# A change to a kernel

A Trainium2 kernel in raw Bass. Each change is traced through the code before it is run; then its result is given, and at the end why.

## The inputs

The reference program's inputs, by name, type and shape:

~~~text
x: float32 [4, 64, 256, 256]
L0_conv_kw1: float32 [1, 1, 8, 8, 2]
L0_conv_kw2: float32 [1, 1, 8, 8, 2]
L0_conv_qw1: float32 [1, 1, 8, 8, 2]
L0_conv_qw2: float32 [1, 1, 8, 8, 2]
L0_conv_vw1: float32 [1, 1, 8, 8, 2]
L0_conv_vw2: float32 [1, 1, 8, 8, 2]
L0_conv_mix_w1: float32 [1, 1, 32, 32, 2]
L0_conv_mix_w2: float32 [1, 1, 32, 32, 2]
L0_conv_mix_bias: float32 [1]
L0_conv_mix_skip_w: float32 [1, 1]
L0_conv_mix_skip_b: float32 [1]
L0_conv_mix_norm_w: float32 [1]
L0_conv_mix_norm_b: float32 [1]
L0_conv_norm1_w: float32 [1]
L0_conv_norm1_b: float32 [1]
L0_conv_an_w: float32 [1]
L0_conv_an_b: float32 [1]
L0_conv_norm2_w: float32 [1]
L0_conv_norm2_b: float32 [1]
L0_conv_mon_w: float32 [1]
L0_conv_mon_b: float32 [1]
~~~

## The kernel

This version passes the check below. Parts that the changes do not touch are left out, as marked.

~~~python
import numpy as np
from contextlib import ExitStack
import concourse.bass as bass
from concourse import mybir
B, IMGS, H, W = 4, 64, 256, 256
GROUPS, GW = 32, 8
HC = WC = 2
NU, NV = 64, 32
LU, LV = 17, 8
LOW = LU * LV
U0 = 8
PAIRS, QUADS, NG = IMGS // 2, IMGS // 4, IMGS // 8
TABLES = 17
LAG = 3
RING = 4
# ... lines 16 to 23 stand in the diff
SCALARS = 9
SC_N1W, SC_N1B, SC_AW, SC_N2W, SC_K, SC_MW, SC_OW, SC_AB, SC_OB = range(SCALARS)
U_ORDER = np.concatenate([np.arange(-8, 9), np.arange(9, 32), np.arange(-32, -8)])
def place(image):
    return 4 * (image // 4) + 2 * (image % 2) + image // 2 % 2
def tables():
    p = np.arange(128)
    u = U_ORDER
    ang = lambda a, b: 2 * np.pi * ((np.outer(a, b)) % 256) / 256
    fwd = np.zeros((128, HC, 2, NU))
    for a in range(HC):
        h = 2 * p + a
        fwd[:, a, 0], fwd[:, a, 1] = np.cos(ang(h, u)), np.sin(ang(h, u))
    gw = np.zeros((128, WC, 2, 2, NV))
    for c in range(WC):
        w = c * 128 + p
        co, si = np.cos(ang(w, np.arange(NV))), np.sin(ang(w, np.arange(NV)))
        gw[:, c, 0, 0], gw[:, c, 0, 1] = co, -si
        gw[:, c, 1, 0], gw[:, c, 1, 1] = -si, -co
# ... lines 43 to 45 left out
    v, w = np.arange(NV), np.arange(W)
    both = np.where(v == 0, 1, 2)[:, None]
    inv_w = np.tile(np.concatenate([both * np.cos(ang(v, w)), -both * np.sin(ang(v, w))]), (2, 1))
    stand = np.arange(IMGS)
    group_of = (p[:, None] // GW == np.arange(16)[None, :])
    side = (stand[:, None] // 2 % 2 == p[None, :] // 64)
    pair = (2 * (stand[:, None] // 4) + stand[:, None] % 2 == np.arange(PAIRS)[None, :])
    rows = np.stack([p % 64 != NV, p % 64 == 0, -1.0 * (p % 64 == NV), p % 64 != U0, p < 64, p >= 64]
# ... lines 54 to 56 left out
    turn = np.zeros((2, 2, NV, 2, 2, NV))
    for v in range(NV):
# ... lines 59 to 62 left out
    return {"t_fwd": f(fwd), "t_w": f(gw), "t_inv_h": f(inv_h), "t_inv_w": f(inv_w),
            "t_group": f(group_of), "t_eye": f(np.eye(IMGS)), "t_side": f(side), "t_pair": f(pair),
            "t_mirror": f(mirror), "t_turn": f(turn), "t_rows": f(rows), "t_sel": f(p[:, None] % GROUPS == np.arange(GROUPS)[None, :])}
def spectral_block(nc, x, mix_re, mix_im, mix_mirror, low_w, low_mix, scalars,
# ... lines 67 to 73 left out
    with ctx:
# ... lines 75 to 79 left out
        Y = sb("Y", [128, WC, 2, IMGS, NU])
        SQ = sb("SQ", [128, RING, HC * W])
        T = sb("T", [128, 4, W])
        QP = sb("QP", [128, QRING, GROUPS])
        FWD = sb("FWD", [128, HC, 128])
        GWT = sb("GWT", [128, WC, 2, 2, NV])
        GWR = sb("GWR", [128, WC, 2, 2, NV])
        TURN = sb("TURN", [128, 128])
        INVH = sb("INVH", [128, 2, H])
        INVW = sb("INVW", [128, W])
# ... lines 90 to 95 left out
        SEL = sb("SEL", [128, GROUPS])
# ... lines 97 to 102 left out
        MIX = sb("MIX", [128, 2, NV])
        OMEGA = sb("OMEGA", [128, NV])
# ... lines 105 to 108 left out
        ALPHA = sb("ALPHA", [128, 2, 8, GROUPS])
        STA = sb("STA", [IMGS, 64])
        MR = sb("MR", [128, 6, GROUPS])
# ... lines 112 to 115 left out
        S = Y[:, 0, 0, :, :].rearrange("p (q t j) n -> p q t j n", t=2, j=2)
# ... lines 117 to 130 left out
        late = Y[0:IMGS, 1, 1, :, :].rearrange("p i u -> p (i u)")
        A, MA, D = (low3(late[:, 64 * i:64 * i + 2 * LOW], 2) for i in (16, 24, 32))
        EI = late[:, 64 * 32 + 2 * LOW:64 * 32 + 2 * LOW + IMGS]
# ... lines 134 to 140 left out
        MRE, MIM, MMIR = af[:, 0:NV], af[:, NV:2 * NV], af[:, 2 * NV:2 * NV + 2]
# ... lines 142 to 147 left out
        psY = [bank(f"psY{i}") for i in range(2)]
# ... lines 149 to 151 left out
        psM = [psY[0], psY[1], psP[2]]
# ... lines 153 to 167 left out
        y_kept = sem("y_kept")
# ... lines 169 to 171 left out
        link = sem("link")
# ... lines 173 to 201 left out
        energy_part = sem("energy_part")
# ... lines 203 to 209 left out
        coef_spread = sem("coef_spread")
        scl_kept = sem("scl_kept")
        c2_kept = sem("c2_kept")
        low_mixed = sem("low_mixed")
        d_made = sem("d_made")
# ... lines 215 to 219 left out
        vector_alpha = sem("vector_alpha")
        x_scaled = sem("x_scaled")
        t_made = sem("t_made")
        t_kept = sem("t_kept")
        synth_made = sem("synth_made")
        out_made = sem("out_made")
        def by_vector(b, i):
            return b == B - 1 and i % 4 == 3 and i >= 16
        def scaled_by_pool(b, n):
            return 64 * b + n - (max(n // 4 - 4, 0) if b == B - 1 else 0)
        def second(b):
            return LAG if b < B - 1 else 1
        def out_bank(b, n):
            return (psP + [psB])[n % 4]
        def second_bank(b):
            return psY[1] if b < B - 1 else psY[0]
        def coef_bank(b, part):
            return second_bank(b) if part else psT[1]
        def low_bank(b, part):
# ... lines 239 to 245 stand in the diff
            return AHEADf[n // 4][:, n % 4, :] if nb and n < AHEAD else Xf[:, n, :]
        def image_in(nb, n):
            return (ahead_in[n // 4], 16 * nb) if nb and n < AHEAD else (loaded(n), 16 * nb + 16)
        def loaded(n):
            return load_first[n // 2] if n % 2 == 0 and n // 2 in HALVED else load_done[n // 2]
        def over(ap, dims):
            return bass.AP(ap.tensor, ap.offset, [list(ap.ap[0])] + dims)
        x_v = x.rearrange("b c (p a) w -> b p c (a w)", a=HC)
        out_v = out.rearrange("b c (p a) w -> b p c (a w)", a=HC)
        block = ctx.enter_context(nc.Block())
        @block.sync
        def _(sp):
            def load_images(nb, n0, n1, done):
                sp.dma_start(Xf[:, n0:n1, :], x_v[nb, :, n0:n1, :]).then_inc(done, 16)
            def store_images(b, n0, n1, done):
                sp.wait_ge(out_made, 64 * b + n1)
                sp.dma_start(out_v[b, :, n0:n1, :], Xf[:, n0:n1, :]).then_inc(done, 16)
            def load(nb, q):
                if q in HALVED:
# ... lines 265 to 284 left out
            small = [(GWT[:, :, :, :, :].rearrange("p a b n v -> p (a b n v)"), t_w), (flat(INVH[:, :, :]), t_inv_h),
                     (INVW[:, :], t_inv_w), (GROUP[:, :], t_group), (EYE[:, :], t_eye), (SEL[:, :], t_sel),
# ... lines 287 to 294 left out
            def batch(b, more):
                if more:
                    sp.wait_ge(products, 8 * b + 5)
                    sp.dma_start(AHEADf[0], x_v[b + 1, :, 0:4, :]).then_inc(ahead_in[0], 16)
                    sp.wait_ge(energy_part, 10 * b + 8)
                    sp.dma_start(AHEADf[1], x_v[b + 1, :, 4:8, :]).then_inc(ahead_in[1], 16)
                for q in range(PAIRS):
                    store(b, q)
                    if more and q > AHEAD // 2:
                        reload(b + 1, q - 1)
                if more:
# ... lines 306 to 308 left out
            for b in range(B):
                batch(b, b < B - 1)
            for q in range(PAIRS):
                sp.wait_ge(store_done[q], 16 * B)
            for q in HALVED:
                sp.wait_ge(store_first[q], 16 * B)
        @block.tensor
        def _(pe):
            mm = nc.tensor.matmul
            def forward(nb, p):
                if not (isinstance(nb, int) and nb == 0 and p < 2):
                    pe.wait_ge(y_kept, 32 * nb + p - 1)
                for i in range(2):
                    pe.wait_ge(*image_in(nb, 2 * p + i))
                    for c in range(WC):
                        for a in range(HC):
                            last = mm(psY[p % 2][:, (2 * i + c) * 128:(2 * i + c + 1) * 128],
# ... lines 326 to 328 left out
            def add_squares(nb, k):
                if nb:
                    pe.wait_ge(t_kept, 32 * (nb - 1) + min(2 * (k + LAG + 1) + 2, 32))
# ... lines 332 to 334 left out
            def raw_modes(b, m, steps):
                for step in steps:
                    c, k = step // 2, step % 2
                    for t in range(2):
                        last = mm(psR[m % 2][64 * t:64 * t + 64, :], GWR[:, c, k, :, :].rearrange("p r v -> p (r v)"),
                                  Y[:, c, k, 16 * m + 8 * t:16 * m + 8 * t + 8, :],
                                  start=step == 0, stop=step == 3)
                    if step == 3:
                        last.then_inc(raw_made, 1)
            def turn_modes(b, m):
# ... lines 345 to 347 left out
                for pair in range(4):
                    for t in range(2):
                        rows = slice(64 * t, 64 * t + 64)
                        last = mm(over(psM[(2 * m + t) % 3][:, 64 * pair:64 * pair + 1], [[256, 2], [1, 64]]),
# ... lines 352 to 354 left out
            def inverse_h(b, q):
                for n, (q0, q1) in enumerate(PIECES):
                    if q == q0:
                        pe.wait_ge(s_ready, 3 * b + n + 1)
                if q:
                    pe.wait_ge(t_kept, 32 * b + 2 * q)
                for part in range(2):
                    for h in range(2):
                        rows = slice(64 * h, 64 * (h + 1))
                        last = mm(psT[h][:, 0:H],
                                  S[rows, q, part, :, :].rearrange("p j n -> p (j n)"),
                                  INVH[rows, part, :], start=part == 0, stop=part == 1)
                last.then_inc(t_made, 1)
            def inverse_w(b, s):
                pe.wait_ge(t_kept, 32 * b + s + 1)
                if s == 1:
                    pe.wait_ge(d_added, 6 * b + 4)
                if s > 1:
                    pe.wait_ge(out_made, 64 * b + 2 * s - 2)
                for a in range(HC):
                    for i in range(2):
                        rows = slice(64 * i, 64 * (i + 1))
                        last = mm(out_bank(b, 2 * s + i)[:, W * a:W * (a + 1)], T[rows, s % 4, 128 * a:128 * (a + 1)],
                                  INVW[rows, :], start=True, stop=True)
# ... lines 379 to 385 stand in the diff
                pe.wait_ge(coef_made, 2 * b + part + 1)
                mm(coef_bank(b, part)[:, 320:416], SIDE[:, :], RC, start=True, stop=True)
                mm(coef_bank(b, part)[:, 416:480], ONES[0:IMGS, :], E2, start=True, stop=True).then_inc(coef_spread, 1)
# ... lines 389 to 394 stand in the diff
                        col = LV * r + v
                        for h in range(2):
                            last = mm(low_bank(b, part)[64 * h:64 * h + LU, col:16 * (j1 - j0):16], vals, EI[:, 2 * j0 + h:2 * j1:2],
                                      start=True, stop=True)
                last.then_inc(d_turned, 1)
            def warm(n):
                for _ in range(n):
                    mm(psZ[0][:, 0:256], ONES[:, :], FWD[:, :, :].rearrange("p a n -> p (a n)"), start=True, stop=True)
            def attend(b):
                warm(WARM[0])
                pe.wait_ge(totals_in, b + 1)
                mm(psTot[:, 0:64], ONES[:, :], TOT, start=True, stop=True).then_inc(totals_made, 1)
                for c in range(WC):
                    mm(psSta[0:IMGS, 16 * c:16 * (c + 1)], Y[:, c, 0, :, U0], GROUP[:, :], start=True, stop=True)
                pe.wait_ge(pad_made, b + 1)
                mm(psSta[0:IMGS, 32:64], PAD, SEL[:, :], start=True, stop=True).then_inc(sums_made, 1)
                warm(WARM[1])
                pe.wait_ge(scaled_w, 4 * b + 2)
# ... lines 413 to 422 left out
                raw_modes(b, 0, (0,))
# ... lines 424 to 428 left out
                raw_modes(b, 0, (1, 2, 3))
                raw_modes(b, 1, (0,))
                pe.wait_ge(qk_ready, b + 1)
                for n in range(8):
                    o, size = (72, 64) if n // 4 else (0, 72)
                    src = QKV[:, (n % 4) // 2, n % 2, o:o + size]
                    last = nc.tensor.transpose(psQ[0:size, 64 * n:64 * (n + 1)], src, EYE[:, :])
                last.then_inc(qk_turned, 1)
                turn_modes(b, 0)
                pe.wait_ge(qk_kept, 2 * b + 2)
                for n in range(4):
                    size, q, k = ((72, n, 2 + n), (64, 2 + n, 4 + n))[n // 2]
                    last = mm(psB[0:IMGS, 256:320], QT[0:size, q, :], QT[0:size, k, :], start=n == 0, stop=n == 3)
                last.then_inc(logits_made, 1)
                raw_modes(b, 1, (1,))
                pe.wait_ge(probs_made, b + 1)
                nc.tensor.transpose(psB[0:IMGS, 320:384], PR[:, 0, :], EYE[:, :]).then_inc(probs_turned, 1)
                pe.wait_ge(probs_kept, b + 1)
                mm(psA[0:IMGS, 0:2 * LOW], PR[:, 1, :], QKV[:, 2, :, :].rearrange("p r n -> p (r n)"),
                   start=True, stop=True).then_inc(att_made, 1)
                raw_modes(b, 1, (2, 3))
                raw_modes(b, 2, (0,))
# ... lines 451 to 463 stand in the diff
                    if new:
                        if u == LAG:
                            pe.wait_ge(mode_weighted, 8 * b + 8)
# ... lines 467 to 475 stand in the diff
                        add_squares(b + 1, u - LAG - 1)
                    if u < QUADS:
# ... lines 478 to 492 stand in the diff
            for n in range(6):
                mm(psZ[0][:, 0:128], ONES[:, :], ONES[:, :], start=True, stop=True)
            pe.wait_ge(fwd_in, 16)
            for k in range(QUADS):
                forward(0, 2 * k)
                forward(0, 2 * k + 1)
                if k:
                    add_squares(0, k - 1)
            pe.wait_ge(tables_in, 16 * TABLES)
            add_squares(0, QUADS - 1)
            pe.wait_ge(setup_done, 1)
            for b in range(B):
                attend(b)
                produce(b, b < B - 1)
        @block.scalar
        def _(act):
            def keep_y(nb, p):
                act.wait_ge(y_made, 32 * nb + p + 1)
                i0 = place(2 * p)
                nc.scalar.activation(Y[:, :, :, i0:i0 + 3:2, :].rearrange("p c k i u -> p i (c k) u"),
                                     psY[p % 2][:, :].rearrange("p (i n u) -> p i n u", i=2, u=NU), ACT.Copy)\
                    .then_inc(y_kept, 1)
# ... lines 515 to 519 left out
            def keep_raw(b, m):
                act.wait_ge(raw_made, 4 * b + m + 1)
                nc.scalar.activation(raw_of(m), psR[m % 2][:, :], ACT.Copy).then_inc(raw_kept, 1)
            def mode_powers(b, g):
                act.wait_ge(modes_made, 8 * b + g + 1)
                nc.scalar.activation(pow_of(g), psM[g % 3][:, 0:256].rearrange("p (j n) -> p j n", j=4),
                                     ACT.Square).then_inc(powers, 1)
            def turn(q0, q1, v1):
                nc.scalar.activation(S[:, q0:q1, 1, :, 0:v1], S[:, q0:q1, 0, :, NV:NV + v1], ACT.Copy)
                return nc.scalar.activation(S[:, q0:q1, 1, :, NV:NV + v1], S[:, q0:q1, 0, :, 0:v1], ACT.Copy, scale=-1.0)
            def turn_group(b, g):
                act.wait_ge(products, 8 * b + g + 1)
                turn(2 * g, 2 * g + 2, NV).then_inc(turned, 1)
            def keep_t(b, p):
                if p in (0, 4 * SPLIT):
                    act.wait_ge(scl_kept, 4 * b + (2 if p == 0 else 4))
                act.wait_ge(t_made, 16 * b + p // 2 + 1)
                if p >= 4:
                    act.wait_ge(synth_made, 64 * b + 2 * p - 6)
                nc.scalar.activation(T[:, p % 4, :], psT[p % 2][:, 0:H], ACT.Identity,
                                     bias=BIA[:, p:p + 1], scale=SCL[:, p:p + 1]).then_inc(t_kept, 1)
            def vector_alphas(b, part):
                if part == 0:
                    act.wait_ge(mode_weighted, 8 * b + 8)
# ... lines 544 to 550 stand in the diff
            def add_one(b, g):
                act.wait_ge(alpha_made, 8 * b + g + 1)
                al = ALPHA[:, g % 2, :, :].rearrange("p i g -> p (i g)")
                nc.scalar.activation(al, al, ACT.Identity, bias=ONES[:, 0:1], scale=1.0).then_inc(one_added, 1)
            def root(b, part):
                act.wait_ge(var_made, 2 * b + part + 1)
                nc.scalar.activation(IM[:, 29:30], IM[:, 28:29], ACT.Sqrt).then_inc(root_made, 1)
            def low_piece(b, n):
                act.wait_ge(d_added, 6 * b + 2 * n + 2)
                turn(*PIECES[n], LV).then_inc(s_ready, 1)
            def attend(b):
                act.wait_ge(gvar_made, b + 1)
                nc.scalar.activation(MR[:, 4, :], MR[:, 3, :], ACT.Sqrt).then_inc(groot_made, 1)
                act.wait_ge(z_raw, 2 * b + 1)
                nc.scalar.activation(ZT.rearrange("p (n i) -> p n i", n=8),
                                     psZ[0][:, :].rearrange("p (i n) -> p n i", n=8), ACT.Copy).then_inc(z_kept, 1)
                act.wait_ge(z_raw, 2 * b + 2)
                nc.scalar.activation(ZT0, psZ[1][0:64, 0:IMGS], ACT.Copy).then_inc(z_kept, 1)
                act.wait_ge(ivar_made, 3 * b + 1)
                nc.scalar.activation(IM[:, 5:6], IM[:, 4:5], ACT.Sqrt).then_inc(iroot_made, 1)
                nc.scalar.activation(IM[:, 21:22], IM[:, 20:21], ACT.Exp)
                keep_raw(b, 0)
                act.wait_ge(qk_turned, b + 1)
                for n in range(2):
                    size = (72, 64)[n]
# ... lines 576 to 621 stand in the diff
                    if 0 < u < QUADS:
# ... lines 623 to 645 stand in the diff
                square(0, 2 * p + 1)
                keep_y(0, p)
            for b in range(B):
                attend(b)
                produce(b, b < B - 1)
        @block.gpsimd
        def _(pool):
            P = nc.gpsimd
            n_table = [0]
            def setup(ins):
                ins.then_inc(setup_pool, 1)
                n_table[0] += 1
                pool.wait_ge(setup_pool, n_table[0])
            def table(out, a, s1, s2, op0, op1=None):
                return P.tensor_scalar(out, a, s1, s2, op0) if op1 is None else \
                    P.tensor_scalar(out, a, s1, s2, op0, op1)
            def scalar_tables():
                k, mw = SC[:, SC_K:SC_K + 1], SC[:, SC_MW:SC_MW + 1]
                setup(P.tensor_tensor(KK[:, 0:1], mw, SC[:, SC_OW:SC_OW + 1], MUL))
# ... lines 665 to 671 left out
            def mixer_tables():
# ... lines 673 to 683 left out
                setup(P.tensor_copy(w3[:, 1:NV], MRE[:, 1:NV]))
# ... lines 685 to 721 left out
            def weigh(b, g):
                pool.wait_ge(powers, 8 * b + g + 1)
                v = pow_of(g).rearrange("p j (r v) -> p j r v", r=2)
                P.tensor_tensor(v, v, over(OMEGA[:, 0:1], [[0, 4], [0, 2], [1, NV]]), MUL).then_inc(powers_weighted, 1)
            def add_products(b, g):
                pool.wait_ge(mode_weighted, 8 * b + g + 1)
                w = weighted_of(g)
                P.tensor_tensor(S[:, 2 * g:2 * g + 2, 0, :, :].rearrange("p q j n -> p q (j n)"),
                                w[:, 0, :].rearrange("p (q n) -> p q n", q=2),
                                w[:, 1, :].rearrange("p (q n) -> p q n", q=2), ADD).then_inc(products, 1)
            def mix_low(b):
                d2 = TMP[:, 1, :, :]
                low_w = lambda r: over(LM[:, r, 0:1], [[0, 2], [1, LOW]])
                pool.wait_ge(att_kept, b + 1)
                pool.wait_ge(raw_made, 4 * b + 2)
                P.tensor_tensor(MA, ATT, low_w(0), MUL).then_inc(low_mixed, 1)
                P.tensor_tensor(d2, ATT[:, ::-1, :], low_w(1), MUL).then_inc(low_mixed, 1)
                P.tensor_copy(A, ATT).then_inc(low_mixed, 1)
                pool.wait_ge(low_mixed, 5 * b + 3)
                for r, op in enumerate((SUB, ADD)):
                    P.tensor_tensor(MA[:, r, :], MA[:, r, :], d2[:, r, :], op).then_inc(low_mixed, 1)
            def alphas(b, g):
                if g in (0, SPLIT):
                    pool.wait_ge(c2_kept, 2 * b + 1 + (g > 0))
                P.tensor_tensor(ALPHA[:, g % 2, :, :], over(MR[:, 5, 0:1], [[0, 8], [1, GROUPS]]),
                                over(C2[:, 8 * g:8 * g + 1], [[1, 8], [0, GROUPS]]), MUL).then_inc(alpha_made, 1)
            def scale_x(b, i):
                if b and i < AHEAD:
                    pool.wait_ge(loaded(i), 16 * b + 16)
                v = X[:, i, :, :].rearrange("p a (g j) -> p a g j", j=GW)
# ... lines 752 to 771 stand in the diff
                        if i == 8 * g and g < NG - 1:
                            if b or g:
                                pool.wait_ge(x_scaled, scaled_by_pool(b, 8 * g))
                            alphas(b, g + 1)
                        if i == 4 * LAG + 12 and b < B - 1:
                            pool.wait_ge(coef_made, 2 * b + 2)
                        if i in behind:
                            weigh(b, behind[i])
                            add_products(b, behind[i])
                        if not by_vector(b, i):
                            scale_x(b, i)
            pool.wait_ge(setup_vec, 3)
            pool.wait_ge(tables_in, 16 * TABLES)
            scalar_tables()
            mixer_tables()
            low_tables()
            for b in range(B):
                batch(b)
        @block.vector
        def _(dve):
# ... lines 792 to 824 left out
            def sum_squares(nb, p):
# ... lines 826 to 828 left out
                for n in (2 * p, 2 * p + 1):
                    dve.wait_ge(squared, 64 * nb + n + 1)
                    V.tensor_reduce(QP[:, 4 * (k % 2) + place(n) % 4, :],
                                    SQ[:, n % RING, :].rearrange("p (a g j) -> p g a j", a=HC, j=GW),
                                    AX.XY, ADD).then_inc(q_summed, 1)
            def weigh_modes(b, g):
                dve.wait_ge(powers, 8 * b + g + 1)
                tt(weighted_of(g).rearrange("p t (n v) -> p t n v", v=NV),
                   psM[g % 3][:, :].rearrange("p (t n v) -> p t n v", t=2, v=NV),
                   over(MIX[:, 0, 0:1], [[NV, 2], [0, 8], [1, NV]]), MUL).then_inc(mode_weighted, 1)
            def fold_powers(b, g):
                dve.wait_ge(powers_weighted, 8 * b + g + 1)
                V.tensor_reduce(FP[:, 4 * g:4 * g + 4], pow_of(g), AX.X, ADD).then_inc(energy_part, 1)
            def attend(b):
                dve.wait_ge(y_kept, 32 * b + 32)
# ... lines 844 to 849 left out
                tt(PAD.rearrange("p (k i) -> p k i", i=4), over(psS[:, 0:1], [[1, 16], [0, 4]]),
                   over(ROWS[:, 6:7], [[0, 16], [1, 4]]), MUL).then_inc(pad_made, 1)
                dve.wait_ge(totals_made, b + 1)
                n_g = 1.0 / (IMGS * H * GW)
                m, q, v, ve, rt, r = (MR[:, n, :] for n in (0, 1, 2, 3, 4, 5))
                step(ts(MR[:, 0:2, :].rearrange("p n g -> p (n g)"), psTot[:, 0:64], n_g, None, MUL))
# ... lines 856 to 860 left out
                step(tt(OWN.rearrange("p (n c g) -> p n c g", n=2, c=WC),
                        over(MR[:, 0, 0:1], [[5 * GROUPS, 2], [16, WC], [1, 16]]),
                        over(GROUP[:, 0:1], [[0, 2], [0, WC], [1, 16]]), MUL))
# ... lines 864 to 876 left out
                mr, rr = MR[0:IMGS, 0, 0:32], MR[0:IMGS, 5, 0:32]
                step(ts(t[0], mr, float(H * GW), None, MUL))
# ... lines 879 to 905 left out
                def weights(n0, n1):
                    n, dst, t = n1 - n0, QKV[:, n0:n1, :, :], TMP[:, 0:n1 - n0, :, :]
                    do(tt(dst, over(LW[:, n0, 0, 0:1], [[2 * LOW, n], [0, 2], [1, LOW]]),
                          over(AT[:, 1, 0:1], [[0, n], [LOW, 2], [1, LOW]]), MUL))
                    do(tt(t, over(LW[:, n0, 1, 0:1], [[2 * LOW, n], [0, 2], [1, LOW]]),
                          over(AT[:, 0, 0:1], [[0, n], [LOW, 2], [1, LOW]]), MUL))
                    wait_link()
                    return tt(dst, dst, t, ADD)
                weights(0, 2).then_inc(qk_ready, 1)
                dve.wait_ge(qk_ready, b + 1)
                do(weights(2, 3))
                dve.wait_ge(logits_made, b + 1)
                step(V.tensor_reduce(im(7), psB[0:IMGS, 256:320], AX.X, ALU.max))
                ts(im(8), im(7), -LOGIT_SCALE, None, MUL).then_inc(max_made, 1)
                do(ts(XL2, XL.rearrange("p r n -> p (r n)"), 2.0, None, MUL))
                dve.wait_ge(exp_made, b + 1)
                step(V.reciprocal(im(10), im(9)))
                ts(PR[:, 0, :], PR[:, 0, :], im(10), None, MUL).then_inc(probs_made, 1)
                do(tt(XO, XL, over(OLOW[:, 0:1], [[0, 2], [1, LOW]]), MUL))
                dve.wait_ge(probs_turned, b + 1)
# ... lines 926 to 933 stand in the diff
                dve.wait_ge(att_kept, b + 1)
                wait_link()
                do(dot(DUMP, ATT, low3(XL2, 2), 2.0, im(15)))
                dve.wait_ge(iroot_made, 3 * b + 2)
                step(V.reciprocal(im(13), im(5)))
                step(ts(im(13), im(13), sc(SC_AW), None, MUL))
                step(stt(im(14), im(11), im(13), im(15), MUL, ADD))
                step(stt(im(14), im(14), im(13), im(2), MUL, ADD))
                ts(im(4), im(14), 0.0, EPS, ALU.max, ADD).then_inc(ivar_made, 1)
                do(ts(im(17), im(14), 0.0, kk(1), ALU.max, MUL))
                do(dot(DUMP, ATT, XO, 2.0, im(27)))
                do(dot(QKV[:, 1, :, :], QKV[:, 0, :, :], over(OLOW[:, 0:1], [[0, 2], [1, LOW]]), 1.0, im(30)))
                wait_link()
                step(stt(im(30), im(30), im(13), im(27), MUL, ADD))
                step(stt(im(30), im(30), im(13), im(26), MUL, ADD))
                do(ts(im(30), im(30), im(17), None, ADD))
                dve.wait_ge(iroot_made, 3 * b + 3)
                step(V.reciprocal(im(16), im(22)))
                do(ts(im(23), im(16), kk(2), None, MUL))
# ... lines 953 to 962 stand in the diff
                weigh_modes(b, 3)
                deviations(b, 0)
                do(ts(EI, EYE[:, :], im(13), None, MUL))
                coefficients(b, 0)
# ... lines 967 to 980 stand in the diff
                dve.wait_ge(energy_sum, 2 * b + part + 1)
                step(ts(im(28), coef_bank(b, part)[0:IMGS, 496:497], im(30), 0.0, ADD, ALU.max))
                ts(im(28), im(28), im(24), EPS * EPS, MUL, ADD).then_inc(var_made, 1)
            def coefficients(b, part):
                dve.wait_ge(root_made, 2 * b + part + 1)
                step(V.reciprocal(im(31), im(29)))
                do(ts(im(32), im(31), im(23), 1.0, MUL, ADD))
                do(ts(im(33), im(31), im(25), kk(5), MUL, ADD))
                do(ts(RC[:, 0:32], PAIR[:, :], im(31), im(16), MUL, MUL))
                wait_link()
                do(ts(im(34), im(32), im(29), im(22), MUL, MUL))
                do(ts(RC[:, 32:64], PAIR[:, :], im(33), None, MUL))
                do(ts(RC[:, 64:96], PAIR[:, :], im(32), None, MUL))
                step(ts(E2, EYE[:, :], im(32), None, MUL))
                V.memset(im(35), 0.0).then_inc(coef_made, 1)
            def low_outputs(b, part):
                if part == 0:
                    dve.wait_ge(low_mixed, 5 * b + 5)
                stt(D, A, im(34), MA, MUL, ADD).then_inc(d_made, 1)
            def keep_spread(b, part):
                p0, p1 = ((0, 4 * SPLIT), (4 * SPLIT, PAIRS))[part]
                ps = coef_bank(b, part)
                dve.wait_ge(coef_spread, 2 * b + part + 1)
                do(ts(BIA[:, p0:p1], ps[:, 352 + p0:352 + p1], ROWS[:, 1:2], None, MUL))
                ts(SCL[:, p0:p1], ps[:, 320 + p0:320 + p1], ROWS[:, 0:1], None, MUL).then_inc(scl_kept, 1)
                wait_link()
                stt(BIA[:, p0:p1], ps[:, 384 + p0:384 + p1], ROWS[:, 2:3], BIA[:, p0:p1], MUL, ADD).then_inc(scl_kept, 1)
                V.tensor_copy(C2[:, 2 * p0:2 * p1], ps[:, 416 + 2 * p0:416 + 2 * p1]).then_inc(c2_kept, 1)
            def add_low(b, n):
                q0, q1 = PIECES[n]
                base = 0 if n < 2 else q0
                dve.wait_ge(d_turned, 2 * b + 1 + (n > 1))
                dve.wait_ge(turned, 8 * b + q1 // 2)
                for h in range(2):
                    rows = slice(64 * h, 64 * h + LU)
                    s = S[rows, q0:q1, 0, :, :].rearrange("p q j (r v) -> p q (j r) v", r=2)[:, :, :, 0:LV]
                    d = low_bank(b, n > 1)[rows, 32 * (q0 - base):32 * (q1 - base)].rearrange("p (q n v) -> p q n v", n=4, v=LV)
                    tt(s, s, d, ADD).then_inc(d_added, 1)
# ... lines 1019 to 1025 stand in the diff
                    dve.wait_ge(x_scaled, scaled_by_pool(b, n) + 1)
                dve.wait_ge(synth_made, 64 * b + n + 1)
                tt(v, v, out_bank(b, n)[:, :], ADD).then_inc(out_made, 1)
# ... lines 1029 to 1037 stand in the diff
                        if u != QUADS - 1:
                            sum_squares(b + 1, 2 * (u - LAG) + 1)
# ... lines 1040 to 1058 stand in the diff
            dve.wait_ge(tables_in, 16 * TABLES)
            dve.wait_ge(setup_done, 1)
            for b in range(B):
                attend(b)
                produce(b, b < B - 1)
def kernel(x, L0_conv_kw1, L0_conv_kw2, L0_conv_qw1, L0_conv_qw2, L0_conv_vw1, L0_conv_vw2, L0_conv_mix_w1,
           L0_conv_mix_w2, L0_conv_mix_bias, L0_conv_mix_skip_w, L0_conv_mix_skip_b, L0_conv_mix_norm_w,
           L0_conv_mix_norm_b, L0_conv_norm1_w, L0_conv_norm1_b, L0_conv_an_w, L0_conv_an_b, L0_conv_norm2_w,
           L0_conv_norm2_b, L0_conv_mon_w, L0_conv_mon_b):
    import concourse.bacc as bacc
    from concourse.bass_utils import run_bass_kernel_spmd
    def low(w1, w2):
        w1, w2 = np.asarray(w1)[0, 0], np.asarray(w2)[0, 0]
        rows = np.concatenate([w2, w1, np.zeros((1,) + w1.shape[1:], w1.dtype)])
        return rows.transpose(2, 0, 1).reshape(-1)
    low_w = np.concatenate([low(L0_conv_qw1, L0_conv_qw2), low(L0_conv_kw1, L0_conv_kw2),
                            low(L0_conv_vw1, L0_conv_vw2)])
    w1, w2 = np.asarray(L0_conv_mix_w1)[0, 0], np.asarray(L0_conv_mix_w2)[0, 0]
    by_u = {u: (w1[u] if u >= 0 else w2[u + 32]) for u in range(-32, 32)}
# ... lines 1078 to 1095 left out
    out = nc.dram_tensor("out", (B, IMGS, H, W), mybir.dt.float32, kind="ExternalOutput").ap()
# ... lines 1097 to 1099 left out
~~~

## The check

Each version is built for the chip and then run in the instruction-level simulator with its race detector on. The run must end, and the outputs must be finite and agree with the reference within bounds. A version can fail by a data race, a semaphore race, a deadlock, NaN or inf, wrong values, a read of memory that it has not written, or a refusal by the build. The simulator fills memory that was never written with NaN and refuses most reads of bytes that still belong to an earlier tile.

## Change 1, to the kernel above

~~~diff
--- before.py
+++ after.py
@@ -16,8 +16,8 @@
 QRING = 8
 AHEAD = 8
 HALVED = (0, PAIRS - 2, PAIRS - 1)
-SPLIT = 5
-WARM = (2, 4)
+SPLIT = 4
+WARM = (2, 3)
 PIECES = ((0, 2), (2, 2 * SPLIT), (2 * SPLIT, QUADS))
 EPS = 1e-5
 LOGIT_SCALE = float(64 * 64) * 64.0
@@ -239,7 +239,7 @@
             return second_bank(b) if part else psB
         def factors(n):
             q = n // 4 - 4
-            return psY[1][:, GROUPS * q:GROUPS * q + 1] if q < 6 else psY[0][:, GROUPS * (q - 6):GROUPS * (q - 6) + 1]
+            return psY[1][:, GROUPS * q:GROUPS * q + 1] if q < 4 else psY[0][:, GROUPS * (q - 4):GROUPS * (q - 4) + 1]
         def image(nb, n):
             return AHEADx[n // 4][:, n % 4, :, :] if nb and n < AHEAD else X[:, n, :, :]
         def flat_image(nb, n):
@@ -379,7 +379,7 @@
                         if a == HC - 1:
                             last.then_inc(synth_made, 1)
             def energy(b, part):
-                pe.wait_ge(energy_part, 10 * b + (6, 10)[part])
+                pe.wait_ge(energy_part, 10 * b + (5, 10)[part])
                 mm(coef_bank(b, part)[0:IMGS, 496:497], FPH, ONES[:, 0:1],
                    start=True, stop=True).then_inc(energy_sum, 1)
             def spread(b, part):
@@ -389,6 +389,8 @@
             def turn_low(b, part):
                 j0, j1 = (0, 4 * SPLIT) if part == 0 else (4 * SPLIT, 32)
                 pe.wait_ge(d_made, 2 * b + part + 1)
+                if part:
+                    pe.wait_ge(c2_kept, 2 * b + 2)
                 for r in range(2):
                     for v in range(LV):
                         vals = D[:, r, :].rearrange("p (u v) -> p u v", v=LV)[:, :, v]
@@ -451,13 +453,14 @@
                 turn_modes(b, 1)
                 raw_modes(b, 2, (1, 2, 3))
                 raw_modes(b, 3, (0,))
+                energy(b, 0)
                 turn_modes(b, 2)
-                raw_modes(b, 3, (1, 2, 3))
-                energy(b, 0)
+                raw_modes(b, 3, (1, 2))
                 spread(b, 0)
                 turn_low(b, 0)
+                raw_modes(b, 3, (3,))
+                inverse_h(b, 0)
                 turn_modes(b, 3)
-                inverse_h(b, 0)
             def produce(b, more):
                 for u in range(QUADS + (LAG if more else 0)):
                     new = more and u >= LAG
@@ -467,9 +470,9 @@
                         forward(b + 1, 2 * (u - LAG))
                         if u == LAG + 1:
                             pe.wait_ge(var_made, 2 * b + 2)
-                        if u == LAG + 4:
+                        if u == LAG + 2:
                             pe.wait_ge(c2_kept, 2 * b + 2)
-                        if u == LAG + 5:
+                        if u == LAG + 3:
                             pe.wait_ge(d_added, 6 * b + 6)
                         forward(b + 1, 2 * (u - LAG) + 1)
                     if new and u > LAG:
@@ -478,15 +481,17 @@
                         inverse_w(b, 2 * u)
                         if u + 1 < QUADS:
                             inverse_h(b, u + 1)
-                        if new and u in (LAG, LAG + 3, LAG + 4):
+                        if new and u in (LAG, LAG + 2):
                             pe.wait_ge(y_kept, 32 * (b + 1) + 2 * (u - LAG) + 2)
                         if u == second(b):
                             energy(b, 1)
-                        if u == second(b) + 3:
-                            spread(b, 1)
-                        if u == second(b) + 4:
+                        if u == second(b) + 2:
                             turn_low(b, 1)
                         inverse_w(b, 2 * u + 1)
+                        if u == second(b) + 1:
+                            if new:
+                                pe.wait_ge(y_kept, 32 * (b + 1) + 2 * (u - LAG) + 2)
+                            spread(b, 1)
                 if more:
                     add_squares(b + 1, QUADS - 1)
             pe.wait_ge(setup_vec, 1)
@@ -544,7 +549,7 @@
                 else:
                     act.wait_ge(d_added, 6 * b + 6)
                     act.wait_ge(powers, 8 * b + 8)
-                for i in ((19, 23, 27, 31, 35, 39), (43, 47, 51, 55, 59, 63))[part]:
+                for i in ((19, 23, 27, 31), (35, 39, 43, 47, 51, 55, 59, 63))[part]:
                     last = nc.scalar.activation(over(factors(i), [[1, GROUPS]]), MR[:, 5, :], ACT.Identity,
                                                 bias=ONES[:, 0:1], scale=C2[:, place(i):place(i) + 1])
                 last.then_inc(vector_alpha, 1)
@@ -576,46 +581,46 @@
                     nc.scalar.activation(QT[0:size, 4 * n:4 * n + 4, :].rearrange("p n i -> p (n i)"),
                                          psQ[0:size, 256 * n:256 * (n + 1)], ACT.Copy).then_inc(qk_kept, 1)
                 mode_powers(b, 0)
+                mode_powers(b, 1)
                 act.wait_ge(max_made, b + 1)
                 nc.scalar.activation(PR[:, 0, :], psB[0:IMGS, 256:320], ACT.Exp, bias=IM[:, 8:9],
                                      scale=LOGIT_SCALE, accum_out=IM[:, 9:10]).then_inc(exp_made, 1)
                 nc.scalar.activation(IM[:, 21:22], IM[:, 20:21], ACT.Sqrt)
-                for k in range(2):
-                    p = 64 * k + NV
-                    nc.scalar.activation(INVW[p:p + 1, :].rearrange("p (g j) -> p g j", j=GW),
-                                         over(MR[p:p + 1, 1, 0:32], [[1, 32], [0, GW]]), ACT.Copy)
                 act.wait_ge(att_made, b + 1)
                 nc.scalar.activation(QKV[:, 0, :, :].rearrange("p r n -> p (r n)"), psA[0:IMGS, 0:2 * LOW], ACT.Square,
                                      accum_out=IM[:, 18:19])
                 nc.scalar.activation(QKV[:, 1, 0, 0:2 * LU], psA[0:IMGS, 0:2 * LOW:LV], ACT.Square,
                                      accum_out=IM[:, 19:20]).then_inc(att_squared, 1)
                 nc.scalar.activation(ATT.rearrange("p r n -> p (r n)"), psA[0:IMGS, 0:2 * LOW], ACT.Copy).then_inc(att_kept, 1)
-                mode_powers(b, 1)
                 def norm_root(m):
                     act.wait_ge(ivar_made, 3 * b + 2 + m)
                     nc.scalar.activation(IM[:, 5 + 17 * m:6 + 17 * m], IM[:, 4:5], ACT.Sqrt).then_inc(iroot_made, 1)
                 norm_root(0)
-                turn_group(b, 0)
                 keep_raw(b, 1)
                 norm_root(1)
+                turn_group(b, 0)
                 mode_powers(b, 2)
+                mode_powers(b, 3)
                 turn_group(b, 1)
-                mode_powers(b, 3)
+                for k in range(2):
+                    p = 64 * k + NV
+                    nc.scalar.activation(INVW[p:p + 1, :].rearrange("p (g j) -> p g j", j=GW),
+                                         over(MR[p:p + 1, 1, 0:32], [[1, 32], [0, GW]]), ACT.Copy)
                 keep_raw(b, 2)
                 turn_group(b, 2)
+                root(b, 0)
                 mode_powers(b, 4)
-                root(b, 0)
                 turn_group(b, 3)
-                mode_powers(b, SPLIT)
-                turn_group(b, 4)
+                mode_powers(b, 5)
                 keep_raw(b, 3)
                 add_one(b, 0)
                 low_piece(b, 0)
-                mode_powers(b, SPLIT + 1)
                 keep_t(b, 0)
                 keep_t(b, 1)
                 low_piece(b, 1)
-                turn_group(b, SPLIT)
+                turn_group(b, 4)
+                mode_powers(b, 6)
+                turn_group(b, 5)
             def produce(b, more):
                 for u in range(QUADS + (LAG if more else 0)):
                     new = more and u >= LAG
@@ -623,23 +628,23 @@
                         keep_t(b, 2 * u)
                         keep_t(b, 2 * u + 1)
                     if u == 0:
-                        mode_powers(b, SPLIT + 2)
+                        mode_powers(b, 7)
                     if u < 2 * NG - 2 and u % 2 == 0:
                         add_one(b, u // 2 + 1)
-                    if not more and u in (2, second(b) + 5):
+                    if not more and u in (2, 6):
                         vector_alphas(b, int(u > 2))
                     if u in (second(b), second(b) + 1):
-                        turn_group(b, SPLIT + 1 + u - second(b))
-                    if u == second(b) + 4:
+                        turn_group(b, 6 + u - second(b))
+                    if u == LAG + 4:
                         act.wait_ge(d_made, 2 * b + 2)
-                    if u == second(b) + 5:
+                    if u == second(b) + 3:
                         low_piece(b, 2)
                     if new:
                         for p in (2 * (u - LAG), 2 * (u - LAG) + 1):
                             square(b + 1, 2 * p)
                             square(b + 1, 2 * p + 1)
                             keep_y(b + 1, p)
-                    if u == second(b) + 1:
+                    if u == second(b):
                         root(b, 1)
             for p in range(PAIRS):
                 square(0, 2 * p)
@@ -752,20 +757,21 @@
                 al = over(ALPHA[:, i // 8 % 2, place(i) % 8, 0:1], [[0, HC], [1, GROUPS], [0, GW]])
                 P.tensor_tensor(v, v, al, MUL).then_inc(x_scaled, 1)
             def batch(b):
-                for g in range(2):
-                    weigh(b, g)
-                    add_products(b, g)
+                weigh(b, 0)
+                weigh(b, 1)
+                add_products(b, 0)
+                add_products(b, 1)
                 mix_low(b)
                 weigh(b, 2)
+                weigh(b, 3)
                 add_products(b, 2)
-                weigh(b, 3)
+                add_products(b, 3)
                 weigh(b, 4)
-                add_products(b, 3)
+                alphas(b, 0)
                 add_products(b, 4)
-                weigh(b, SPLIT)
-                alphas(b, 0)
-                add_products(b, SPLIT)
-                behind = {2: SPLIT + 1, 8 if b < B - 1 else 3: SPLIT + 2}
+                weigh(b, 5)
+                add_products(b, 5)
+                behind = {2: 6, 8 if b < B - 1 else 4: 7}
                 for g in range(NG):
                     pool.wait_ge(one_added, 8 * b + g + 1)
                     for i in range(8 * g, 8 * g + 8):
@@ -926,8 +932,9 @@
                 V.tensor_copy(PR[:, 1, :], psB[0:IMGS, 320:384]).then_inc(probs_kept, 1)
                 wait_link()
                 do(ts(XL2[:, ::LV], XL2[:, ::LV], 0.5, None, MUL))
+                weigh_modes(b, 0)
+                weigh_modes(b, 1)
                 do(dot(DUMP, XO, XL, 1.0, im(26)))
-                weigh_modes(b, 0)
                 dve.wait_ge(att_squared, b + 1)
                 step(stt(im(11), im(18), 2.0, im(19), MUL, SUB))
                 ts(im(4), im(11), EPS, None, ADD).then_inc(ivar_made, 1)
@@ -953,10 +960,8 @@
                 step(ts(im(24), im(16), sc(SC_N2W), None, MUL))
                 do(ts(im(24), im(24), im(24), kk(3), MUL, MUL))
                 do(ts(im(25), im(23), im(0), -1.0, MUL, MUL))
-                fold_powers(b, 0)
-                weigh_modes(b, 1)
                 weigh_modes(b, 2)
-                for g in range(1, SPLIT):
+                for g in range(SPLIT):
                     fold_powers(b, g)
                 wait_link()
                 halve_energies(b, 0)
@@ -967,14 +972,13 @@
                 low_outputs(b, 0)
                 weigh_modes(b, 4)
                 keep_spread(b, 0)
-                weigh_modes(b, SPLIT)
+                weigh_modes(b, 5)
                 add_low(b, 0)
                 add_low(b, 1)
-                fold_powers(b, SPLIT)
-                weigh_modes(b, SPLIT + 1)
-                fold_powers(b, SPLIT + 1)
+                fold_powers(b, 4)
+                fold_powers(b, 5)
             def halve_energies(b, part):
-                dve.wait_ge(energy_part, 10 * b + (5, 9)[part])
+                dve.wait_ge(energy_part, 10 * b + (4, 9)[part])
                 tt(FPH.rearrange("p (j h) -> p j h", h=2), over(FP[:, 0:1], [[1, 32], [0, 2]]), over(ROWS[:, 4:5], [[0, 32], [1, 2]]), MUL)\
                     .then_inc(energy_part, 1)
             def deviations(b, part):
@@ -1019,7 +1023,7 @@
             def finish(b, n):
                 v = Xf[:, n, :]
                 if by_vector(b, n):
-                    dve.wait_ge(vector_alpha, 1 + (n >= 40))
+                    dve.wait_ge(vector_alpha, 1 + (n >= 32))
                     xs = X[:, n, :, :].rearrange("p a (g j) -> p a g j", j=GW)
                     step(tt(xs, xs, over(factors(n), [[0, HC], [1, GROUPS], [0, GW]]), MUL))
                 else:
@@ -1029,9 +1033,12 @@
             def produce(b, more):
                 for u in range(QUADS + (LAG if more else 0)):
                     if u == 0:
-                        weigh_modes(b, SPLIT + 2)
+                        weigh_modes(b, 6)
+                        fold_powers(b, 6)
+                    if u == 1:
+                        weigh_modes(b, 7)
                     if u == (2 if more else 1):
-                        fold_powers(b, SPLIT + 2)
+                        fold_powers(b, 7)
                         halve_energies(b, 1)
                     if more and u >= LAG:
                         sum_squares(b + 1, 2 * (u - LAG))
@@ -1040,19 +1047,18 @@
                     if u < QUADS:
                         for n in range(4 * u, 4 * u + 4):
                             finish(b, n)
-                            if n % 4 == (2 if more else 1):
-                                second_part(b, u, more)
+                            second_part(b, u, n % 4, 2 if more else 1)
                     if more and u == QUADS - 1:
                         sum_squares(b + 1, 2 * (u - LAG) + 1)
-            def second_part(b, u, more):
-                if u == second(b):
+            def second_part(b, u, i, late):
+                if (u, i) == (second(b), late):
                     deviations(b, 1)
-                if u == second(b) + (2 if more else 1):
+                if (u, i) == (second(b) + 1, 0):
                     coefficients(b, 1)
-                if u == second(b) + 3:
+                    low_outputs(b, 1)
+                if (u, i) == (second(b) + 1, 3):
                     keep_spread(b, 1)
-                    low_outputs(b, 1)
-                if u == second(b) + 4:
+                if (u, i) == (second(b) + 2, late):
                     add_low(b, 2)
             for p in range(PAIRS):
                 sum_squares(0, p)
~~~

### Trace

1. Hunks in order.
- SPLIT goes 5 to 4 and WARM[1] goes 4 to 3. PIECES becomes (0,2),(2,8),(8,16).
- `factors` moves its boundary: 4 columns sets in psY[1], 8 in psY[0].
- `energy` waits for 5 instead of 6. `turn_low` part 1 gains a `c2_kept` wait.
- PE attend moves `energy(b,0)`, splits raw step 3 off, and puts `inverse_h(b,0)` before `turn_modes(b,3)`.
- PE produce moves the psY[1] waits, spread and turn_low.
- `vector_alphas` lists are re-split.
- ACT attend/produce reorders powers, turns, root, INVW rows.
- Pool reorders weigh/add; `behind` changes.
- DVE reorders weigh/fold, `halve_energies` waits for 4, `finish` switches at n 32, and `second_part` takes (u,i).

2. Counts of `energy_part`. DVE folds 0..3 give 4, `halve_energies(b,0)` waits for 4 and makes 5, and PE waits for 5. Folds 4,5 (attend), 6 (u=0), 7 give 9; part 1 waits for 9 and makes 10. The total stays 10 per batch. SP's wait for 10b+8 still means fold 6 is complete, as it did with 5+1+2.

3. Widths with SPLIT 4. `turn_low` part 0 uses j 0..15, hence columns 0..255 of psB; part 1 j 16..31, columns 0..255 of the second bank, clear of 320:480 and 496. `add_low` n=2 reads `32 * (16-8)` = 256 columns. keep_t waits again at p=16, alphas at g=4: C2 columns 32 on, which part 1 writes. `inverse_h` waits for s_ready 3 at q=8. All boundaries agree.

4. Could attend deadlock? PE turns 0 before the logits, so ACT powers 0 and 1 can run before `max_made`. DVE's weigh 0,1 need only those. ACT `norm_root(0)`, `keep_raw(1)`, `norm_root(1)` need ivar 2, raw_made 2, ivar 3, all free of ACT's `turn_group(0)`. Powers 2,3 need turn_modes(1), ahead of energy on PE. Pool weighs 0..3 without needing mode_weighted 3, so folds 0..3 finish, and energy(0) runs. DVE weigh 3, deviations(0), then ACT root(0): before it stand products 2 and 3 and raw_made 3, all available. Coefficients, spread, d_made 1, turn_low(0), raw step 3, then ACT keep_raw(3) follow. ACT turn_group(3) needs products 4, met by weigh 3. DVE `add_low(b,1)` needs turned 4, issued before keep_raw(3). ACT add_one(0) needs alphas(0), which needs c2_kept 1. Then low_piece(0), inverse_h(0), turn_modes(3), powers 6. turn_group(5) needs mode_weighted 6, already issued. No cycle in attend.

5. Does the earlier `inverse_h(b,0)` hit a live bank? It writes psT[0] and psT[1]. It waits s_ready 3b+1, from ACT low_piece(0), which follows keep_raw(3) and waits d_added 2, after keep_spread(0) has read psT[1]. Both possible readers are finished.

6. Does the earlier `energy(b,0)` hit one? It writes psT[1] while raw 2 may be unkept and raw 3 is open. The lines defining psR, psQ, psA and psZ are left out. Before the change energy followed raw 3 with no raw_kept 4 wait, so psR[1] cannot be psT[1]; psR[0] cannot be excluded that way, since turn_modes(2) stood before. That remains open. The attention banks are read before iroot 3b+3, so energy_part 5 covers them.

7. D and EI lie in plane (1,1) from image 32: 2048 to 2383 floats, so images 32..37, read by raw 2. EI is written after deviations(0), hence after energy(0), which PE issues after raw 2's step 3; matmuls complete in order. Raw 3's late step reads images 48..63 of plane (1,1), which D and EI do not touch.

8. AHEADf[0] is loaded at products 5. Formerly that implied all raw 3. Now add_products(4) follows `alphas(b,0)`, which needs c2_kept 1, hence spread(0), issued after raw 3 steps 1 and 2. Only step 3, plane (1,1), is not implied. It also formerly implied fold 4; now only folds 0..3. Where AHEADf and pow_of lie is left out. AHEADf[1] is guarded by fold 6, unchanged. No printed line shows an overlap.

9. Middle batch produce, second=3. u=3: forward p=0,1, y_kept +2, energy(1) into psY[1] column 496, then inverse_w(7). DVE (3,2) runs deviations after image 14; ACT root(1) at the end of u=3. u=4: forward p=3 rewrites psY[1] only after `var_made` 2b+2. DVE coefficients and low_outputs run after image 16. PE inverse_w(9), y_kept +4, spread(1). DVE (4,3) needs image 19, issued before spread, then reads. u=5: forward p=5 waits c2_kept; y_kept +6; turn_low(1), inverse_w(11). DVE (5,2) needs image 22, from that inverse_w(11), then add_low(2), needing turned 8: ACT turn_group(7) at u=4, products 8 from pool i=8. u=6: forward p=7 waits d_added 6. Every psY[1] tenant is fenced, and the order drains.

10. Is D safe for low_outputs(1)? turn_low(0) read it, and add_low(0) waited d_turned. A and MA (images 16..28) are rewritten by keep_y p=8 on, at u=7, where ACT waits d_made 2. D and EI fall at p=16, u=11, after d_added 6 in low_piece(2) at u=6.

11. Last batch, second=1, second bank psY[0]. DVE folds 7 at u=1; pool weighs 7 at i=4, before images 4 and 5 that DVE needs. Energy at u=1 precedes inverse_w(3); deviations after image 5. Root at u=1, coefficients (2,0), spread after inverse_w(5), keep_spread after image 11, turn_low at u=3 before inverse_w(7), add_low at (3,1) after image 13. ACT low_piece(2) at u=4. Factors part 0 at u=2 go to psY[1] 0:128 after mode_weighted 8, with C2 columns up to place(31)=31, part 0. Part 1 at u=6 goes to psY[0] 0:256 after d_added 6; image 63 gives q-4=7. `n >= 32` picks the second count for image 35. PE and DVE are both off psY[0] by then. The operands fit.

12. psP[2] holds g=5 before inverse_w(1) writes image 2. That waits d_added 4, and DVE issues weigh_modes(5), whose wait covers powers 5, before add_low(1). psB's low columns are covered by the same wait. INVW rows 32 and 96 are written later by ACT, yet before keep_t, so t_kept orders inverse_w after them; no printed write of MR row 1 intervenes.

13. FP beyond 16 columns in part 0 is stale or initial; its setup lines are left out. Those rows feed only images 32 up, which part 1 recomputes and part 0's selections drop.

14. Weighing: printed lines show matching counts and no cycle. The riskiest new access is spread(1)/turn_low(1) in psY[1] between the forwards, closed by the added y_kept waits and `pe.wait_ge(c2_kept, 2 * b + 2)`. What remains is hidden aliasing for energy(0) and AHEADf[0]; a race there would be the likeliest failure. The forecast is a pass.

Verdict before the run: it passes the check (chance of passing: 75 in 100).

### Result

The version passed the check. It also gave the right result on a Trainium2 chip.

## Why change 1 passed

A near version failed with a data race:

~~~text
PsumBankConflict: PSUM bank conflict (core 0): DVE READ(psY0) and the earlier PE WRITE(psY0) both use PSUM bank 0, partitions 0-31, and nothing orders them: the earlier instruction is PE instruction #2375 and engine DVE is only synchronized with PE instructions through #2366.
Prior Instruction I-3887 :  PE Matmult wait:S[d_made]>=8 out=[dt.float32@psY0_set:[[512, 17], [16, 16]]] in=[dt.float32@Y_set+14640:[[16384, 64], [2, 16]], dt.float32@Y_set+14336:[[16384, 64], [8, 17]]] start_tensor_calc=True stop_tensor_calc=True tile_size=(64, 32) tile_position=(0, 0) 
[cut]
~~~

From that version to this one:

~~~diff
--- before.py
+++ after.py
@@ -390,4 +390,6 @@
                 j0, j1 = (0, 4 * SPLIT) if part == 0 else (4 * SPLIT, 32)
                 pe.wait_ge(d_made, 2 * b + part + 1)
+                if part:
+                    pe.wait_ge(c2_kept, 2 * b + 2)
                 for r in range(2):
                     for v in range(LV):
~~~

The tight place is the last batch, b = 3, where part 1 shares psY[0]. PE issues `spread(b, 1)` at u = 2 and `turn_low(b, 1)` at u = 3. DVE reads the spread result in `keep_spread` after image 11. The change moved `low_outputs(b, 1)` to (2, 0), ahead of that read, so `d_made` 8 no longer implies it. In the kernel before the change `keep_spread` stood before `low_outputs`, and `d_made` carried the order.

PE's other waits do not help: of DVE, `inverse_w(6)` asks only for `out_made` 64b + 10, images 0 to 9. The added `pe.wait_ge(c2_kept, 2 * b + 2)` does: its increment is on the last copy of `keep_spread`.

The near version lacks exactly that wait. Its message names a PE write into psY0 after `wait:S[d_made]>=8`, 16 columns at step 16, the first `turn_low` matmul. DVE is synchronized through #2366, likely spread's second matmul; four matmuls of `inverse_w(6)` and four of `inverse_h(4)` then lead to #2375. The DVE read is likely `keep_spread`.

The deciding rule is the Trainium skill's PSUM page: two engines must not use one bank and quadrant at once, and the chip does not arbitrate. The message applies it to partitions 0-31. Earlier batches already wait for `c2_kept` before `forward` at u = 5.

The trace in hindsight. The forecast was right. Step 11 came nearest: it lists "keep_spread after image 11, turn_low at u=3 before inverse_w(7)" but never asks what orders the two in psY[0]. Step 14 quotes the deciding wait, yet places the risk "in psY[1] between the forwards", where the wait before `forward` at u = 5 already serves. The added wait closes the real risk in full, but the trace never argues the order in psY[0] in the last batch. Steps 5, 6, 8 and 13 lean on left-out lines. The simulator pass settles that energy(0) and the load of AHEADf[0] meet no race there, and that FP's later columns do no harm; the chip run shows a right result but not that every order is guarded.

To carry over. When a change moves a producer ahead of a reader of a shared PSUM bank, check each batch's bank choice separately: a wait on that producer's semaphore may no longer cover the read before the next matmul into the bank.
